# A change to a kernel

A Trainium2 kernel in raw Bass. Each change is traced through the code before it is run; then its result is given, and at the end why.

## The inputs

From the reference program:

~~~python
kernel_name = 'mk_gnn_ffn_d2_gnn_r8_5d7cdc'
~~~

The reference program's inputs, by name, type and shape:

~~~text
x: float32 [1250, 1024]
src: int32 [21250]
dst: int32 [21250]
L0_gnn_W_self0: float32 [1024, 1024]
L0_gnn_W_neigh0: float32 [1024, 1024]
L0_gnn_b0: float32 [1024]
L0_gnn_W_self1: float32 [1024, 1024]
L0_gnn_W_neigh1: float32 [1024, 1024]
L0_gnn_b1: float32 [1024]
L0_ffn_G1_R: float32 [1, 32, 4, 32]
L0_ffn_G2_R: float32 [4, 16, 1, 16]
L0_ffn_G1_I: float32 [1, 32, 4, 32]
L0_ffn_G2_I: float32 [4, 16, 1, 16]
L0_ffn_bias_real: float32 [512]
L0_ffn_bias_imag: float32 [512]
L1_gnn_W: float32 [1024, 1024]
L1_gnn_a: float32 [1, 2048]
L1_ffn_norm_weight: float32 [1024]
L1_ffn_router_weight: float32 [8, 1024]
L1_ffn_gate_up_weight: float32 [8, 704, 1024]
L1_ffn_down_weight: float32 [8, 1024, 352]
L1_ffn_residual_alpha: float32 []
~~~

## The kernel

This version passes the check below. Parts that the changes do not touch are left out, as marked.

~~~python
import numpy as np
import concourse.bass as bass
from concourse import mybir
from contextlib import ExitStack
F32 = mybir.dt.float32
F32R = mybir.dt.float32r
ALU = mybir.AluOpType
ACT = mybir.ActivationFunctionType
AX = mybir.AxisListType
N, P, D = 1250, 125, 1024
T, K, H = N // P, D // 128, D // 2
BASE = 16512
# ... lines 13 to 16 left out
WH_AT = RAW_AT + W_BYTES
WL_AT = WH_AT + W_BYTES
GH_AT = WL_AT + W_BYTES
GL_AT = GH_AT + G_BYTES
# ... lines 21 to 23 left out
HANDED_AT = CONST_AT - 5024
# ... lines 25 to 34 left out
class Consts:
# ... lines 36 to 44 left out
    def load_slice(self, eng, w, n):
        slot = n % self.SLOTS
        rows = w[n % K * 128:(n % K + 1) * 128, :]
# ... lines 48 to 56 stand in the diff
    def __init__(self, nc, const, ctx, weights, wh, wl, gh, gl, counts, scores):
        self.nc, self.const, self.weights = nc, const, weights
        self.wh, self.wl, self.gh, self.gl, self.scores = wh, wl, gh, gl, scores
# ... lines 60 to 63 left out
        local = Map(nc, RAW_AT, "dense")
# ... lines 65 to 68 left out
        self.x_own = local("x_own", [P, D])
# ... lines 70 to 72 left out
        local = Map(nc, self.unfold_at, "dense")
# ... lines 74 to 76 left out
        local = Map(nc, LOCAL_AT, "dense")
        self.counts = [counts, Map(nc, local.at, "dense")("counts", [P, T, P], F32R)]
# ... lines 79 to 88 left out
        local = Map(nc, GL_AT, "dense_ffn")
        local.at = GL_AT + G_BYTES - 6 * 4 * D
# ... lines 91 to 93 left out
        self.ffn_y = [local(f"y{u}", [P, D]) for u in range(2)]
    def load_slice(self, eng, n):
        self.const.load_slice(eng, self.weights[n // K], n)
class WeightSlices:
    def __init__(self, nc, d, name, index, before):
        sem = lambda s: nc.alloc_semaphore(f"{name}_{s}")
        self.d, self.index, self.before = d, index, before
        self.next_unfolded = index + 1 == d.UNFOLDED
        self.high, self.low, self.used = sem("w_high"), sem("w_low"), sem("w_used")
    def convert(self, act, k):
# ... lines 104 to 109 left out
        act.activation(d.wh[:, k, :], d.raw[:, n % d.SLOTS, :], ACT.Copy).then_inc(self.high, 1)
# ... lines 111 to 117 left out
    def split(self, dve, k):
        d, n = self.d, self.index * K + k
        dve.wait_ge(self.high, k + 1)
        dve.tensor_tensor(d.wl[:, k, :], d.raw[:, n % d.SLOTS, :], d.wh[:, k, :].bitcast(F32), ALU.subtract).then_inc(self.low, 1)
class Aggregate:
    def __init__(self, nc, d, name, index, before, xt_in, counts_by_src, counts_loaded, bias, residual, out):
        sem = lambda s: nc.alloc_semaphore(f"{name}_{s}")
        self.d, self.before, self.after = d, before, None
        if before is not None:
            before.after = self
        self.xt_in, self.counts_by_src, self.counts_loaded = xt_in, counts_by_src, counts_loaded
        self.bias, self.residual, self.out = bias, residual, out
# ... lines 130 to 132 left out
        self.x_loaded = sem("x_loaded")
# ... lines 134 to 138 left out
        self.mean_ready = sem("mean_ready")
# ... lines 140 to 153 stand in the diff
            u = (t + 1) % 2 if isinstance(t, int) else side
            if not first:
                if not isinstance(t, int) or t + 1 < T:
                    sp.wait_ge(self.agg_ready, 2 * t)
                    load_counts(sp, d.counts[u], self.counts_by_src, self.counts_loaded[u], t + 1)
# ... lines 159 to 166 left out
            if first:
                load_counts(sp, d.counts[1], self.counts_by_src, self.counts_loaded[1], 1)
            sp.dma_start(d.xt[1][:, :, :, :].bitcast(F32),
                         self.xt_in[bass.ds(t, 1), :, :, :, :].rearrange("o p a k n -> (o p) a k n")).then_inc(self.xt_loaded, 16)
            if self.residual is not None:
                if not first:
# ... lines 173 to 179 stand in the diff
        if self.before is None:
# ... lines 181 to 191 left out
    def gpsimd(self, pool):
# ... lines 193 to 197 left out
        def tile(t):
            for j in range(2):
# ... lines 200 to 206 stand in the diff
                    pool.tensor_tensor(d.mean[j][:, :], d.mean[j][:, :], d.x_own[:, cols], ALU.add).then_inc(self.mean_ready, 1)
# ... lines 208 to 214 left out
    def scalar(self, act):
# ... lines 216 to 223 left out
        def scale(t, u):
            act.wait_ge(self.y_ready, 2 * t)
            act.wait_ge(self.agg_ready, 2 * t + 2)
            for j in range(2):
                act.activation(d.mean[j][:, :], d.agg[u][j][0:P, :], ACT.Copy,
                               scale=d.dinv[:, bass.ds(t, 1)]).then_inc(self.mean_scaled, 1)
# ... lines 230 to 248 left out
    def add(self, dve, t, u):
        d = self.d
        for j in range(2):
# ... lines 252 to 258 stand in the diff
            self.w.split(dve, k)
        if self.before is not None:
            self.before.vector_tail(dve)
        self.w.split(dve, K - 1)
        if self.before is None:
# ... lines 264 to 270 left out
        self.add(dve, T - 1, 1)
# ... lines 272 to 278 stand in the diff
            for j in range(2):
                cols = slice(j * H, (j + 1) * H)
# ... lines 281 to 332 left out
class Project:
    def __init__(self, nc, d, name, index, before, rows, result, normalize=False, relu=False, xt_out=None,
                 bias=None, out=None, score_w=None, counts_ahead=None, unfold=None):
        sem = lambda s: nc.alloc_semaphore(f"{name}_{s}")
        self.d, self.before, self.after = d, before, None
        before.after = self
        self.rows, self.result, self.normalize, self.relu = rows, result, normalize, relu
# ... lines 340 to 342 left out
        self.x_loaded = [sem(f"x_loaded{u}") for u in range(2)]
# ... lines 344 to 364 left out
        if result == "residual":
            self.biased_ready = sem("biased_ready")
            self.y_ready = sem("y_ready")
            self.y_stored = [sem(f"y_stored{u}") for u in range(2)]
# ... lines 369 to 373 left out
    def xn_of(self, u):
# ... lines 375 to 381 stand in the diff
        eng.wait_ge(self.xt_low, T)
    def load(self, sp, t, u, pair):
# ... lines 384 to 390 left out
        else:
            sp.wait_ge(self.turned_ready, t - 1)
            if self.result == "residual":
# ... lines 394 to 400 stand in the diff
                     self.d.xt[u][:, :, :, :].bitcast(F32)).then_inc(self.xt_stored[u], 16)
    def sync(self, sp):
        def step(pair, u):
            self.load(sp, pair * 2 + (u + 2), u, pair + 1)
            if self.xt_out is not None:
# ... lines 406 to 434 left out
            pool.tensor_tensor(d.rstd[u][:, :], d.rstd[u][:, :], d.power[:, :], ALU.pow).then_inc(self.rstd_ready, 1)
# ... lines 436 to 442 stand in the diff
    def gpsimd(self, pool):
        if self.unfold is not None:
            self.unfold_all(pool)
        if self.result == "residual":
# ... lines 447 to 449 left out
        if self.normalize:
# ... lines 451 to 453 left out
            for u in range(2):
# ... lines 455 to 461 stand in the diff
# ... lines 462 to 466 left out
    def unfold_all(self, pool):
# ... lines 468 to 470 left out
        local = Map(self.d.nc, self.d.unfold_at, "unfold")
# ... lines 472 to 479 left out
        for part in range(2):
            pool.dma_start(first[:, part, :, :, :].rearrange("p k c b -> p k (c b)"),
                           train1[part].rearrange("(k p) n -> p k n", p=128)).then_inc(self.trains_loaded, 16)
            pool.dma_start(second[:, part, :, :].rearrange("p c e -> p (c e)"), train2[part]).then_inc(self.trains_loaded, 16)
# ... lines 484 to 487 left out
        with pool.Fori(0, KT) as k:
            done = [0]
            def then(ins):
                done[0] += 1
                ins.then_inc(self.unfold_step, 1)
                pool.wait_ge(self.unfold_step, steps * k + done[0])
# ... lines 494 to 506 left out
            for src, i, j in ((w_part[0], 0, 0), (w_part[0], 1, 1), (w_part[1], 0, 1), (minus, 1, 0)):
                pool.dma_start(w_out[bass.ds(k * 128 + i * H, 128), j * H:(j + 1) * H], src[:, :]).then_inc(self.unfold_stored, 16)
# ... lines 509 to 522 left out
    def result_high(self, act, t, u):
        d = self.d
        for j in range(2):
            if self.result == "residual":
                continue
            act.wait_ge(self.acc_ready, 2 * t + j + 1)
            act.activation(d.gh[0:P, bass.ds(t, 1), j * H:(j + 1) * H].rearrange("p o n -> p (o n)"),
                           d.own[u][j][0:P, :], ACT.Copy).then_inc(self.acc_high, 1)
# ... lines 531 to 537 stand in the diff
            self.before.scalar_scale_last(act)
# ... lines 539 to 544 left out
        self.turn_high(act, 1, 1, 0)
# ... lines 546 to 552 stand in the diff
                self.store_y(act, pair * 2 + u, u)
# ... lines 554 to 556 left out
        if self.after is None:
            self.scalar_tail(act)
    def scalar_tail(self, act):
        self.result_high(act, T - 1, 1)
# ... lines 561 to 567 stand in the diff
            dve.bn_stats(d.stats[u][:, 6 * j:6 * j + 6], d.x[u][:, j * H:(j + 1) * H]).then_inc(self.stats_ready, 1)
        dve.wait_ge(self.stats_ready, 2 * t + 2)
        dve.memset(d.waits[:, :], 0.0)
        dve.bn_aggr(d.moments[u][:, :], d.stats[u][:, :]).then_inc(self.moments_ready, 1)
    def apply(self, dve, t, u):
        d = self.d
        if not self.normalize:
            return
        dve.wait_ge(self.rstd_ready, t + 1)
        if self.result == "residual":
            if isinstance(t, int) and t == 0:
                dve.wait_ge(self.before.agg_ready, 2 * T)
            else:
                dve.wait_ge(self.turned_ready, t)
        dve.tensor_scalar(self.xn_of(u)[:, :], d.x[u][:, :], d.moments[u][:, 0:1], d.rstd[u][:, 0:1],
                          ALU.subtract, ALU.mult).then_inc(self.xn_ready, 1)
# ... lines 584 to 596 left out
    def result_of(self, dve, t, u, pair):
        d = self.d
        for j in range(2):
            cols = slice(j * H, (j + 1) * H)
            if self.result == "residual":
# ... lines 602 to 608 stand in the diff
                if self.result == "scores":
                    for c in range(2):
                        dve.wait_ge(self.scored, 4 * t)
                        dve.tensor_tensor_reduce(d.products[j][:, c, :], d.own[u][j][0:P, :], d.att_row[:, c, cols],
                                                 1.0, 0.0, ALU.mult, ALU.add,
# ... lines 614 to 616 left out
                dve.tensor_tensor(low, d.own[u][j][0:P, :], high.bitcast(F32), ALU.subtract).then_inc(self.acc_free, 1)
# ... lines 618 to 648 left out
    def turn(self, pe, t, u, pair):
        d = self.d
# ... lines 651 to 657 stand in the diff
            pe.wait_ge(self.xt_low, t)
        for k in range(K):
            ins = pe.transpose(d.turned[k // 4][:, k % 4, :], self.xn_of(u)[:, k * 128:(k + 1) * 128], d.ident)
            if k == K - 1:
                ins.then_inc(self.turned_ready, 1)
    def tensor(self, pe):
# ... lines 664 to 680 left out
        def products(t, u, j, first):
            if not first:
                pe.wait_ge(self.y_ready if self.result == "residual" else self.acc_free, 2 * t + j - 3)
# ... lines 684 to 688 left out
        def products_last():
            pe.wait_ge(self.y_ready if self.result == "residual" else self.acc_free, 2 * T - 4)
# ... lines 691 to 756 left out
CHUNKS = 168
STEP = 4
RING = 16
COLUMNS = CHUNKS + STEP
NONE = 2047
CLOSE = 8
WINDOW = 50
WINDOWS = N // WINDOW
WQ = WINDOW * T
WINDOW_SLOT = [0, 1, 0, 1, 2]
def count_project_phase(nc, name, const, edges_dst_chunks, edges_src_cols, edges_dst_cols, first_w, next_w, rows, xt_out,
# ... lines 768 to 773 left out
    with ExitStack() as ctx:
        ps = lambda s, shape: ctx.enter_context(nc.psum_tensor(f"{name}_{s}", shape, F32))
        local = Map(nc, RAW_AT, name)
        hot_row = local("hot_row", [128, RING, WQ], F16)
        hot_column = local("hot_column", [128, RING, P + 3], F16)
        local.at = max(local.at, RAW_AT + 4 * D * (const.SLOTS + 1))
        by_dst_last = Map(nc, local.at, name)("by_dst_last", [P, N])
        row_in = [local(f"row_in{i}", [128, COLUMNS]) for i in range(3)]
        iota = local("iota", [128, WQ], F16)
        base = local("base", [128, WINDOWS])
        row_no = local("row_no", [128, COLUMNS])
        column_no = local("column_no", [128, COLUMNS])
        bounds = local("bounds", [1, WINDOWS], I32)
# ... lines 787 to 794 left out
        by_dst = local("by_dst", [P, N])
        assert local.at <= WH_AT, local.at
        local = Map(nc, LOCAL_AT, name)
        xt = [local(f"xt{u}", [128, 2, K, P], F32R) for u in range(2)]
        by_src = [local(f"by_src{u}", [P, T, P], F32R) for u in range(2)]
# ... lines 800 to 803 left out
        local = Map(nc, GH_AT, name)
        iota_i = local("iota_i", [128, WQ], I32)
        base_i = local("base_i", [128, WINDOWS], I32)
        chunks_i = local("chunks_i", [CHUNKS // 2, 2, EDGE_TILE], I32)
        src_i = local("src_i", [128, COLUMNS], I32)
        dst_i = local("dst_i", [128, COLUMNS], I32)
        chunks_f = local("chunks_f", [CHUNKS // 2, 2, EDGE_TILE])
        src = local("src", [128, COLUMNS])
        dst = local("dst", [128, COLUMNS])
        tile_no = [local(f"tile_no{i}", [128, COLUMNS]) for i in range(2)]
        least, most = local("least", [CHUNKS // 2, 2]), local("most", [CHUNKS // 2, 2])
        least_row, most_row = local("least_row", [WINDOWS, CHUNKS]), local("most_row", [WINDOWS, CHUNKS])
        below_last_i, after_first_i = local("below_last_i", [WINDOWS, CHUNKS], I32), local("after_first_i", [WINDOWS, CHUNKS], I32)
        below_last, after_first = local("below_last", [WINDOWS, CHUNKS]), local("after_first", [WINDOWS, CHUNKS])
        node_i = local("node_i", [WINDOWS, 2], I32)
        node = local("node", [WINDOWS, 2])
        begun, inside = local("begun", [WINDOWS, CHUNKS]), local("inside", [WINDOWS, CHUNKS])
        first_of, last_of = local("first_of", [WINDOWS, CHUNKS]), local("last_of", [WINDOWS, CHUNKS])
        first, after, last, packed = (local(s, [WINDOWS, 1]) for s in ("first", "after", "last", "packed"))
        assert local.at <= GH_AT + row_nine, local.at
        w_raw = Map(nc, GL_AT, name)("w_raw", [128, K, D])
        ident = const.ident
        counted = [ps(f"counted{b}", [128, 512]) for b in range(2)]
# ... lines 827 to 840 left out
        packed_up = sem("packed_up")
        bounds_ready = sem("bounds_ready")
        x_loaded = [sem(f"x_loaded{u}") for u in range(2)]
# ... lines 844 to 861 left out
        dst_stored = sem("dst_stored")
        src_stored = [sem(f"src_stored{u}") for u in range(2)]
        deg_ready = sem("deg_ready")
        deg_step = sem("deg_step")
        w_high = sem("w_high")
        w_low = sem("w_low")
        fixed = lambda t: isinstance(t, int)
# ... lines 869 to 877 left out
        def window_of(eng, v, q):
            w = eng.value_load(bounds[0:1, bass.ds(q * 5 + v, 1)], min_val=256, max_val=CHUNKS * 256 + CHUNKS - 1)
            return w & 255, w >> 8
        block = ctx.enter_context(nc.Block())
# ... lines 882 to 896 stand in the diff
                             xt[u][:, :, :, :].bitcast(F32)).then_inc(xt_stored[u], 16)
                if not fixed(t) or t + 2 < T:
                    sp.wait_ge(turned_ready, t + 1)
                    load_x(t + 2, u)
# ... lines 901 to 907 stand in the diff
            sp.dma_start(src_i[:, :], edges_src_cols).then_inc(cols_loaded, 16)
            sp.dma_start(dst_i[:, :], edges_dst_cols).then_inc(cols_loaded, 16)
            for t in range(2):
                load_x(t, t)
            tiles(sp, step)
            store_by_dst(T - 1)
        @block.gpsimd
        def _(pool):
            pool.iota(const.square[:, :], pattern=[[1, 128]], base=0, channel_multiplier=-1).then_inc(const_made, 1)
            pool.memset(const.power[:, :], -0.5).then_inc(const_made, 1)
            pool.memset(const.eps[:, :], 1e-5).then_inc(const_made, 1)
            pool.iota(below_last_i[:, :], pattern=[[1, 2], [2, CHUNKS // 2]], base=1 - CHUNKS, channel_multiplier=0).then_inc(made, 1)
            pool.iota(after_first_i[:, :], pattern=[[1, 2], [2, CHUNKS // 2]], base=1, channel_multiplier=0).then_inc(made, 1)
            pool.iota(node_i[:, :], pattern=[[WINDOW, 2]], base=0, channel_multiplier=WINDOW).then_inc(made, 1)
            pool.iota(iota_i[:, :], pattern=[[1, WQ]], base=0, channel_multiplier=0).then_inc(made, 1)
            pool.iota(base_i[:, :], pattern=[[WQ, WINDOWS]], base=0, channel_multiplier=0).then_inc(made, 1)
# ... lines 924 to 929 left out
            def degree(t, u):
# ... lines 931 to 933 left out
                pool.tensor_tensor(const.dinv[:, bass.ds(t, 1)], deg_two[u][:, :], deg_parts[u][:, 2:3], ALU.add).then_inc(deg_ready, 1)
# ... lines 935 to 944 left out
        def _(act):
            def turn(t, u, q):
                act.wait_ge(turned_ready, t + 1)
                if not (fixed(t) and t < 2):
                    act.wait_ge(acc_ready, 2 * t - 2)
                    act.wait_ge(xt_stored[u], 16 * q)
                for r in range(2):
                    act.activation(xt[u][:, 0, 4 * r:4 * r + 4, :], turned[r][:, :, :], ACT.Copy).then_inc(xt_high, 1)
            def evict(v, q):
# ... lines 954 to 960 stand in the diff
                    ins.then_inc(by_src_ready, 1)
            def round_of(t, u, q, r):
                k0, kn = ROUNDS[r]
# ... lines 964 to 970 stand in the diff
                               ACT.Copy, accum_out=deg_parts[u][:, r:r + 1]).then_inc(by_dst_ready, 1)
            def high(t, j):
                act.wait_ge(acc_ready, 2 * t + j + 1)
                act.activation(gh[0:P, bass.ds(t, 1), j * H:(j + 1) * H].rearrange("p o n -> p (o n)"),
# ... lines 975 to 1013 left out
            for i in range(W_PARTS):
                ks = slice(i * K // W_PARTS, (i + 1) * K // W_PARTS)
                act.dma_start(w_raw[:, ks, :], parts[:, ks, :]).then_inc(w_loaded[i], 16)
            for k in range(K):
# ... lines 1018 to 1021 left out
                act.activation(wh[:, k, :], w_raw[:, k, :], ACT.Copy).then_inc(w_high, 1)
            tiles(act, step)
        @block.vector
        def _(dve):
            n = [0]
            def then(ins, wait=True):
                n[0] += 1
                ins.then_inc(step_done, 1)
                if wait:
                    dve.wait_ge(step_done, n[0])
# ... lines 1032 to 1038 stand in the diff
                dve.memset(waits[:, :], 0.0)
                dve.bn_aggr(moments[u][:, :], stats[u][:, :]).then_inc(moments_ready, 1)
            def apply(t, u):
                dve.wait_ge(rstd_ready, t + 1)
                dve.tensor_scalar(x[u][:, :], x[u][:, :], moments[u][:, 0:1], rstd[u][:, 0:1],
                                  ALU.subtract, ALU.mult).then_inc(xn_ready, 1)
            def turn(t, u):
                for r in range(2):
                    dve.wait_ge(xt_high, 2 * t + r + 1)
                    ins = dve.tensor_tensor(xt[u][:, 1, 4 * r:4 * r + 4, :], turned[r][:, :, :],
                                            xt[u][:, 0, 4 * r:4 * r + 4, :].bitcast(F32), ALU.subtract)
                ins.then_inc(xt_low, 1)
            def low(t, j):
                dve.wait_ge(acc_high, 2 * t + j + 1)
                part = lambda g: g[0:P, bass.ds(t, 1), j * H:(j + 1) * H].rearrange("p o n -> p (o n)")
                dve.tensor_tensor(part(gl), acc[j][0:P, :], part(gh).bitcast(F32), ALU.subtract).then_inc(acc_free, 1)
            def rows_in(v, w):
                dve.tensor_scalar(row_in[WINDOW_SLOT[v]][:, :], row_no[:, :], base[:, bass.ds(w, 1)], None,
                                  ALU.subtract).then_inc(row_in_ready, 1)
            def hots(v, q):
# ... lines 1059 to 1062 left out
                with dve.Fori(begin, end, STEP) as c:
                    quarter = dve.snap(dve.snap(done) & (RING - STEP))
                    dve.wait_ge(hot_free, dve.snap(done) + STEP)
                    columns, rows = hot_column[:, bass.ds(quarter, STEP), :], hot_row[:, bass.ds(quarter, STEP), :]
                    of_column, of_row = column_no[:, bass.ds(c, STEP)], rows_of[:, bass.ds(c, STEP)]
                    for h in range(STEP):
                        dve.tensor_scalar(columns[:, h, 0:P], iota[:, 0:P], of_column[:, h:h + 1], None, ALU.is_equal)
                        dve.tensor_scalar(rows[:, h, :], iota[:, :], of_row[:, h:h + 1], None, ALU.is_equal).then_inc(hot_ready, 1)
# ... lines 1071 to 1073 left out
            def step(t, u, q):
# ... lines 1075 to 1091 left out
                low(t, 1)
# ... lines 1093 to 1098 stand in the diff
            dve.wait_ge(chunks_loaded, 16)
# ... lines 1100 to 1104 left out
            then(dve.tensor_copy(after_first[:, :], after_first_i[:, :]), False)
# ... lines 1106 to 1111 stand in the diff
            then(dve.tensor_scalar(begun[:, :], least_row[:, :], node[:, 1:2], None, ALU.is_lt))
            then(dve.scalar_tensor_tensor(inside[:, :], most_row[:, :], node[:, 0:1], begun[:, :], ALU.is_ge, ALU.mult))
            then(dve.tensor_tensor(first_of[:, :], below_last[:, :], inside[:, :], ALU.mult), False)
            then(dve.tensor_tensor(last_of[:, :], after_first[:, :], inside[:, :], ALU.mult))
            then(dve.tensor_reduce(first[:, :], first_of[:, :], AX.X, ALU.min), False)
            then(dve.tensor_reduce(last[:, :], last_of[:, :], AX.X, ALU.max))
            then(dve.tensor_scalar(first[:, :], first[:, :], float(CHUNKS - 1), None, ALU.add))
# ... lines 1119 to 1124 stand in the diff
            then(dve.tensor_scalar(tile_no[1][:, :], src[:, :], float(P), None, ALU.is_ge))
            for k in range(2, T):
                then(dve.scalar_tensor_tensor(tile_no[k % 2][:, :], src[:, :], float(k * P), tile_no[1 - k % 2][:, :], ALU.is_ge, ALU.add))
# ... lines 1128 to 1149 stand in the diff
            hots(0, 0)
# ... lines 1151 to 1156 left out
        def _(pe):
            pe.wait_ge(consts, 2)
            pe.sem_inc(hot_free, RING)
            done = pe.alloc_register(f"{name}_hot_used")
            pe.reg_mov(done, 0)
            def turn(t, u):
                pe.wait_ge(xn_ready, t + 1)
                pe.wait_ge(xt_low, t)
                for k in range(K):
                    ins = pe.transpose(turned[k // 4][:, k % 4, :], x[u][:, k * 128:(k + 1) * 128], ident[0:P, 0:P])
                ins.then_inc(turned_ready, 1)
            def count(v, q):
# ... lines 1169 to 1173 left out
                with pe.Fori(begin, end, STEP):
                    quarter = pe.snap(pe.snap(done) & (RING - STEP))
                    columns, rows = hot_column[:, bass.ds(quarter, STEP), :], hot_row[:, bass.ds(quarter, STEP), :]
                    pe.wait_ge(hot_ready, pe.snap(done) + STEP)
# ... lines 1178 to 1249 left out
            pe.matmul(counted[1][0:1, 0:WINDOWS], packed[:, :], ident[0:WINDOWS, 0:WINDOWS], start=True, stop=True).then_inc(packed_up, 1)
            turn(0, 0)
            pe.wait_ge(bounds_ready, 1)
            tiles(pe, step)
    def stored_rows(eng):
        for u in range(2):
# ... lines 1256 to 1263 stand in the diff
    EXPERTS = 8
# ... lines 1265 to 1268 left out
    with ExitStack() as ctx:
        ps = lambda s, shape: ctx.enter_context(nc.psum_tensor(f"{name}_{s}", shape, F32))
        local = Map(nc, RAW_AT, name)
        counts = [local(f"counts{u}", [P, T, P]) for u in range(2)]
# ... lines 1273 to 1283 left out
        local = Map(nc, LOCAL_AT, name)
        token = [local(f"token{u}", [P, D]) for u in range(2)]
# ... lines 1286 to 1310 left out
        counts_loaded = [sem(f"counts_loaded{u}") for u in range(2)]
        x_loaded = [sem(f"x_loaded{u}") for u in range(2)]
# ... lines 1313 to 1338 left out
        base_stored = [sem(f"base_stored{u}") for u in range(2)]
        token_stored = [sem(f"token_stored{u}") for u in range(2)]
# ... lines 1341 to 1348 left out
        fixed = lambda t: isinstance(t, int)
        block = ctx.enter_context(nc.Block())
        @block.sync
        def _(sp):
# ... lines 1353 to 1364 stand in the diff
                    load_counts(t + 3, 1 - u)
                if not (fixed(t) and t == 0):
                    finish(t - 1, 1 - u, q + u - 1)
# ... lines 1368 to 1376 stand in the diff
                load_x(t, t)
            sp.wait_ge(weight_ready, 1)
            load_counts(2, 0)
# ... lines 1380 to 1387 stand in the diff
        @block.gpsimd
        def _(pool):
            pool.iota(square[:, :], pattern=[[1, P]], base=0, channel_multiplier=-1).then_inc(made, 1)
# ... lines 1391 to 1403 left out
            def step(t, u, q):
                done = [0]
                def then(ins):
                    done[0] += 1
                    ins.then_inc(pool_step, 1)
                    pool.wait_ge(pool_step, 8 * t + done[0])
# ... lines 1410 to 1430 left out
        def _(act):
# ... lines 1432 to 1443 left out
            def turn(t):
                act.wait_ge(turned_ready, t + 1)
                act.wait_ge(logit_ready, t)
                for r in range(2):
                    ins = act.activation(token_t[:, 4 * r:4 * r + 4, :], turned[r], ACT.Copy)
                ins.then_inc(token_t_ready, 1)
# ... lines 1450 to 1502 left out
        def _(dve):
# ... lines 1504 to 1506 left out
            def edge_leaky(t, u):
                dve.wait_ge(z_ready, t + 1)
                dve.wait_ge(weight_ready, t)
# ... lines 1510 to 1516 stand in the diff
                dve.wait_ge(ph_ready, t + 1)
                dve.tensor_tensor(pl[u][:, :, :], weight[:, :, :], ph[u][:, :, :].bitcast(F32), ALU.subtract).then_inc(pl_ready, 1)
            def step(t, u, q):
# ... lines 1520 to 1525 left out
# ... lines 1526 to 1532 stand in the diff
# ... lines 1533 to 1537 left out
                dve.memset(waits[:, :], 0.0)
# ... lines 1539 to 1545 stand in the diff
                if ahead:
# ... lines 1547 to 1554 left out
        def _(pe):
# ... lines 1556 to 1576 left out
            def turn(t, u):
                pe.wait_ge(token_ready, t + 1)
                pe.wait_ge(token_t_ready, t)
                pe.wait_ge(logit_read, t)
                for k in range(K):
                    ins = pe.transpose(turned[k // 4][:, k % 4, :], token[u][:, k * 128:(k + 1) * 128], ident[:, :])
                ins.then_inc(turned_ready, 1)
# ... lines 1584 to 1638 left out
def route_phase(nc, name, buffers, logits, alpha, gate_up_t, down_t):
    sem = lambda s: nc.alloc_semaphore(f"{name}_{s}")
    E = EXPERTS
    with ExitStack() as ctx:
        ps = lambda s, shape: ctx.enter_context(nc.psum_tensor(f"{name}_{s}", shape, F32))
        local = Map(nc, buffers.place.at, name)
# ... lines 1645 to 1710 left out
        w_high = sem("w_high")
# ... lines 1712 to 1767 left out
            def then(ins, wait=True):
                n[0] += 1
                ins.then_inc(step, 1)
                if wait:
                    dve.wait_ge(step, n[0])
# ... lines 1773 to 1858 left out
def expert_phase(nc, name, buffers, tokens, gate_up_t, down_t, out):
    sem = lambda s: nc.alloc_semaphore(f"{name}_{s}")
    E, KU, W2 = EXPERTS, K, 2 * HID
    with ExitStack() as ctx:
        ps = lambda s, shape: ctx.enter_context(nc.psum_tensor(f"{name}_{s}", shape, F32))
        local = buffers.place
# ... lines 1865 to 1888 left out
        w_high = sem("w_high")
# ... lines 1890 to 1952 left out
        def _(act):
            def split(e, side, p):
                ups, downs = PIECES[p]
                act.wait_ge(raw_loaded[p], 16 * PIECE_LOADS[p] * e)
                if ups:
                    ins = act.activation(up_w[:, side, 0, slice(*ups), :], up_raw[:, slice(*ups), :], ACT.Copy)
                for d in downs:
                    ins = act.activation(down_w[:, side, 0, d, :], down_raw[:, d, :], ACT.Copy)
                ins.then_inc(w_high, 1)
# ... lines 1962 to 2011 left out
        def _(dve):
            def split(e, side, p):
                ups, downs = PIECES[p]
                dve.wait_ge(w_high, 4 * e + (p - 3))
                if ups:
                    ks = slice(*ups)
                    ins = dve.tensor_tensor(up_w[:, side, 1, ks, :], up_raw[:, ks, :], up_w[:, side, 0, ks, :].bitcast(F32), ALU.subtract)
                for d in downs:
                    ins = dve.tensor_tensor(down_w[:, side, 1, d, :], down_raw[:, d, :], down_w[:, side, 0, d, :].bitcast(F32), ALU.subtract)
                ins.then_inc(w_ready, 1)
# ... lines 2022 to 2068 left out
        def _(pe):
            def turn_x(i):
                pe.wait_ge(gathered, 16 * i + 16)
                def turn(side):
                    for k in range(K):
                        ins = pe.transpose(turned[k // 4][:, k % 4, :], x[:, side, k * 128:(k + 1) * 128], ident[:, :])
                    ins.then_inc(x_turned, 1)
# ... lines 2076 to 2121 left out
def gnn_ffn_gnn_moe_kernel(nc, x, edges_src_cols, edges_dst_cols, edges_dst_chunks, w_self0, w_neigh0, bias0,
                           w_self1, w_neigh1, bias1, train1, train2, ffn_bias, att_w, att_a, norm_w, router_t,
                           gate_up_t, down_t, alpha, out):
    dram = lambda name, shape, dt=F32: nc.dram_tensor(name, shape, dt, kind="Internal").ap()
    counts_by_src = dram("counts_by_src", [T, P, T, P])
    counts_by_dst = dram("counts_by_dst", [T, P, T, P])
# ... lines 2128 to 2133 left out
    tokens = dram("tokens", [N, D])
    logits = dram("logits", [P, T, EXPERTS])
    place = lambda name, shape, dt, at: nc.alloc_sbuf_tensor_at(name, shape, dt, offset=BASE + at)
    wh = place("wh", [128, K, D], F32R, WH_AT)
    wl = place("wl", [128, K, D], F32R, WL_AT)
    gh = place("gh", [128, T, DG], F32R, GH_AT)
    gl = place("gl", [128, T, DG], F32R, GL_AT)
    counts = place("counts", [P, T, P], F32R, HANDED_AT)
    scores = place("scores", [P, T, 2], F32, HANDED_AT)
    counts_loaded = [[nc.alloc_semaphore(f"counts_loaded{i}{u}") for u in range(2)] for i in range(2)]
# ... lines 2144 to 2146 left out
    before = nc.snapshot_sems()
# ... lines 2148 to 2154 left out
    before = nc.snapshot_sems()
# ... lines 2156 to 2163 left out
def _layout(inputs):
    a = {k: np.asarray(v) for k, v in inputs.items()}
    pad = np.full(COLUMNS * EDGE_TILE - a["src"].shape[0], NONE, a["src"].dtype)
    src = np.concatenate([a["src"], pad])
    dst = np.concatenate([a["dst"], pad])
# ... lines 2169 to 2199 left out
~~~

## The check

Each version is built for the chip and then run in the instruction-level simulator with its race detector on. The run must end, and the outputs must be finite and agree with the reference within bounds. A version can fail by a data race, a semaphore race, a deadlock, NaN or inf, wrong values, a read of memory that it has not written, or a refusal by the build. The simulator fills memory that was never written with NaN and refuses most reads of bytes that still belong to an earlier tile.

## Change 1, to the kernel above

~~~diff
--- before.py
+++ after.py
@@ -48,9 +48,12 @@
         eng.dma_start(self.raw[:, slot, :], rows).then_inc(self.raw_loaded[slot], 16)
 def node_rows(x, t):
     return x[bass.ds(t * P, P), :]
+LANDED = 32
+def move_rows(eng, to, rows, landed):
+    for part in (slice(0, 112), slice(112, P)):
+        eng.dma_start(to[part], rows[part]).then_inc(landed, 16)
 def load_counts(eng, counts, counts_by_src, done, t):
-    eng.dma_start(counts[:, :, :].bitcast(F32),
-                  counts_by_src[bass.ds(t, 1), :, :, :].rearrange("o s k d -> (o s) k d")).then_inc(done, 16)
+    move_rows(eng, counts[:, :, :].bitcast(F32), counts_by_src[bass.ds(t, 1), :, :, :].rearrange("o s k d -> (o s) k d"), done)
 class Dense:
     SLOTS = Consts.SLOTS
     UNFOLDED = 3
@@ -140,14 +143,14 @@
         self.y_ready = sem("y_ready")
         self.y_stored = sem("y_stored")
     def out_stored(self, eng, t):
-        eng.wait_ge(self.y_stored, 16 * (t + 1))
+        eng.wait_ge(self.y_stored, LANDED * (t + 1))
     def banks_free(self, eng, u):
         eng.wait_ge(self.y_ready, 2 * (T - 1 + u))
     def turned_free(self, eng):
         eng.wait_ge(self.mean_scaled, 2 * (T - 1))
     def store(self, sp, t):
         sp.wait_ge(self.y_ready, 2 * t + 2)
-        sp.dma_start(node_rows(self.out, t), self.d.y[:, :]).then_inc(self.y_stored, 16)
+        move_rows(sp, node_rows(self.out, t), self.d.y[:, :], self.y_stored)
     def sync(self, sp):
         d = self.d
         def loads_of(t, first, side=None):
@@ -173,7 +176,7 @@
                     sp.wait_ge(self.mean_ready, 2 * t)
                 else:
                     sp.wait_ge(self.before.unfold_stored, 64 * (H // 128))
-                sp.dma_start(d.x_own[:, :], node_rows(self.residual, t)).then_inc(self.x_loaded, 16)
+                move_rows(sp, d.x_own[:, :], node_rows(self.residual, t), self.x_loaded)
         store = lambda t: self.store(sp, t)
         loads_of(0, True)
         loads_of(1, False)
@@ -200,7 +203,7 @@
                 cols = slice(j * H, (j + 1) * H)
                 if self.residual is not None:
                     if j == 0:
-                        pool.wait_ge(self.x_loaded, 16 * t + 16)
+                        pool.wait_ge(self.x_loaded, LANDED * t + LANDED)
                         pool.tensor_tensor(d.x_own[:, :], d.x_own[:, :], d.bias_row[:, :], ALU.add).then_inc(self.x_biased, 1)
                         pool.wait_ge(self.x_biased, t + 1)
                     pool.wait_ge(self.mean_scaled, 2 * t + j + 1)
@@ -252,7 +255,7 @@
             dve.wait_ge(self.mean_ready, 2 * t + j + 1)
             if j == 0:
                 dve.wait_ge(self.own_ready, 2 * t + 2)
-                dve.wait_ge(self.y_stored, 16 * t)
+                dve.wait_ge(self.y_stored, LANDED * t)
             dve.tensor_tensor(d.y[:, j * H:(j + 1) * H], d.own[u][j][0:P, :], d.mean[j][:, :], ALU.add).then_inc(self.y_ready, 1)
     def vector(self, dve):
         for k in range(K - 1):
@@ -272,7 +275,7 @@
     def tensor(self, pe):
         d = self.d
         def neighbours(t, u, first, pair=None):
-            pe.wait_ge(self.counts_loaded[u], 16 * (t // 2 if pair is None else pair) + 16)
+            pe.wait_ge(self.counts_loaded[u], LANDED * (t // 2 if pair is None else pair) + LANDED)
             ahead = first and u == 0 and self.before is not None
             if ahead:
                 pe.wait_ge(self.before.acc_free, 2 * T - 2)
@@ -375,7 +378,7 @@
         return self.d.xn if self.result == "residual" else self.d.x[u]
     def out_stored(self, eng, t):
         u, pair = (t % 2, t // 2) if isinstance(t, int) else t
-        eng.wait_ge(self.y_stored[u], 16 * pair + 16)
+        eng.wait_ge(self.y_stored[u], LANDED * pair + LANDED)
     def banks_free(self, eng, u):
         eng.wait_ge(self.y_ready, 2 * (T - 1 + u))
     def turned_free(self, eng):
@@ -394,7 +397,7 @@
                 sp.wait_ge(self.biased_ready, t - 1)
             if isinstance(self.before, Project):
                 self.before.out_stored(sp, (u, pair))
-        sp.dma_start(self.d.x[u][:, :], node_rows(self.rows, t)).then_inc(self.x_loaded[u], 16)
+        move_rows(sp, self.d.x[u][:, :], node_rows(self.rows, t), self.x_loaded[u])
     def store_xt(self, sp, t, u):
         sp.wait_ge(self.xt_low, t + 1)
         sp.dma_start(self.xt_out[bass.ds(t, 1), :, :, :, :].rearrange("o p a k n -> (o p) a k n"),
@@ -436,7 +439,7 @@
     def bias_of(self, pool, t, u, pair):
         d = self.d
         if self.result == "residual":
-            pool.wait_ge(self.x_loaded[u], pair * 16 + 16)
+            pool.wait_ge(self.x_loaded[u], pair * LANDED + LANDED)
             if not (isinstance(pair, int) and pair == 0):
                 pool.wait_ge(self.y_ready, 2 * t - 2)
             pool.tensor_tensor(d.biased[u][:, :], d.x[u][:, :], d.ffn_bias[:, :], ALU.add).then_inc(self.biased_ready, 1)
@@ -455,7 +458,7 @@
                 self.rstd_of(pool, 2 + u, u)
                 self.bias_of(pool, 2 + u, u, 1)
             if self.after is not None:
-                pool.wait_ge(self.before.y_stored, 16 * T)
+                pool.wait_ge(self.before.y_stored, LANDED * T)
                 pool.dma_start(self.d.att_row[:, :, :].rearrange("p c n -> p (c n)"),
                                self.after.score_w.broadcast_to([P, 2 * D])).then_inc(self.after.extra, 16)
             with pool.Fori(2, T // 2) as pair:
@@ -531,7 +534,7 @@
     def store_y(self, act, t, u):
         if self.result == "residual":
             act.wait_ge(self.y_ready, 2 * t + 2)
-            act.dma_start(node_rows(self.out, t), self.d.ffn_y[u][:, :]).then_inc(self.y_stored[u], 16)
+            move_rows(act, node_rows(self.out, t), self.d.ffn_y[u][:, :], self.y_stored[u])
     def scalar(self, act):
         d = self.d
         if isinstance(self.before, Aggregate):
@@ -546,7 +549,7 @@
         self.w.refill(act, K - 1)
         if self.result == "scores":
             for u in range(2):
-                act.wait_ge(self.before.y_stored[u], 16 * (T // 2))
+                act.wait_ge(self.before.y_stored[u], LANDED * (T // 2))
         self.result_high(act, 0, 0)
         with act.Fori(0, T // 2 - 1) as pair:
             for u in range(2):
@@ -561,7 +564,7 @@
         self.store_y(act, T - 1, 1)
     def stats_of(self, dve, t, u, pair):
         d = self.d
-        dve.wait_ge(self.x_loaded[u], 16 * (pair + 1))
+        dve.wait_ge(self.x_loaded[u], LANDED * (pair + 1))
         if not self.normalize:
             return
         for j in range(2):
@@ -602,7 +605,7 @@
                 dve.wait_ge(self.acc_ready, 2 * t + j + 1)
                 if j == 0:
                     dve.wait_ge(self.biased_ready, t + 1)
-                    dve.wait_ge(self.y_stored[u], 16 * pair)
+                    dve.wait_ge(self.y_stored[u], LANDED * pair)
                 dve.tensor_tensor(d.ffn_y[u][:, cols], d.own[u][j][0:P, :], d.biased[u][:, cols], ALU.add).then_inc(self.y_ready, 1)
             else:
                 dve.wait_ge(self.acc_high, 2 * t + j + 1)
@@ -651,7 +654,7 @@
         if self.normalize:
             pe.wait_ge(self.xn_ready, t + 1)
         else:
-            pe.wait_ge(self.x_loaded[u], 16 * (pair + 1))
+            pe.wait_ge(self.x_loaded[u], LANDED * (pair + 1))
         if isinstance(t, int) and t == 0:
             self.before.turned_free(pe)
         else:
@@ -882,15 +885,15 @@
         @block.sync
         def _(sp):
             def load_x(t, u):
-                sp.dma_start(x[u][:, :], node_rows(rows, t)).then_inc(x_loaded[u], 16)
+                move_rows(sp, x[u][:, :], node_rows(rows, t), x_loaded[u])
             def store_by_src(t, u, q):
                 sp.wait_ge(by_src_ready, parts_done(u, q))
-                sp.dma_start(counts_by_src[bass.ds(t, 1), :, :, :].rearrange("o s k d -> (o s) k d"),
-                             by_src[u][:, :, :].bitcast(F32)).then_inc(src_stored[u], 16)
+                move_rows(sp, counts_by_src[bass.ds(t, 1), :, :, :].rearrange("o s k d -> (o s) k d"),
+                          by_src[u][:, :, :].bitcast(F32), src_stored[u])
             def store_by_dst(t):
                 sp.wait_ge(by_dst_ready, 3 * t + 3)
-                sp.dma_start(counts_by_dst[:, :, bass.ds(t, 1), :].rearrange("t d o s -> d (t o) s"),
-                             (by_dst_last if fixed(t) and t == T - 1 else by_dst)[:, :].rearrange("d (t s) -> d t s", s=P)).then_inc(dst_stored, 16)
+                move_rows(sp, counts_by_dst[:, :, bass.ds(t, 1), :].rearrange("t d o s -> d (t o) s"),
+                          (by_dst_last if fixed(t) and t == T - 1 else by_dst)[:, :].rearrange("d (t s) -> d t s", s=P), dst_stored)
             def step(t, u, q):
                 sp.wait_ge(xt_low, t + 1)
                 sp.dma_start(xt_out[bass.ds(t, 1), :, :, :, :].rearrange("o p a k n -> (o p) a k n"),
@@ -901,7 +904,7 @@
                 if not (fixed(t) and t == 0):
                     store_by_dst(t - 1)
                 if fixed(t) and t == T - 1:
-                    sp.wait_ge(src_stored[0], 16 * (T // 2 - 1))
+                    sp.wait_ge(src_stored[0], LANDED * (T // 2 - 1))
                     load_counts(sp, *counts_ahead, 0)
                 store_by_src(t, u, q)
             sp.dma_start(chunks_i[:, :, :], edges_dst_chunks).then_inc(chunks_loaded, 16)
@@ -954,7 +957,7 @@
                 act.wait_ge(counted_ready, q * 5 + (v + 1))
                 for n, (u, d0, at, dn) in enumerate(PARTS[v]):
                     if (v, n) in ((0, 0), (2, 1)) and not (fixed(q) and q == 0):
-                        act.wait_ge(src_stored[u], 16 * q)
+                        act.wait_ge(src_stored[u], LANDED * q)
                         act.wait_ge(round_ready, 6 * q - (3 if u == 0 else 0))
                     ins = act.activation(by_src[u][:, :, d0:d0 + dn],
                                          counted[v % 2][0:P, at * T:(at + dn) * T].rearrange("b (d a) -> b a d", a=T), ACT.Copy)
@@ -964,7 +967,7 @@
                 act.wait_ge(round_ready, 3 * t + r + 1)
                 last = fixed(t) and t == T - 1
                 if r == 0 and not last and not (fixed(t) and t == 0):
-                    act.wait_ge(dst_stored, 16 * t)
+                    act.wait_ge(dst_stored, LANDED * t)
                 if r == 0 and not (fixed(t) and t < 2):
                     act.wait_ge(deg_ready, t - 1)
                 act.activation((by_dst_last if last else by_dst)[:, k0 * P:(k0 + kn) * P], count_turned[(u + r) % 2][0:P, 0:kn * P],
@@ -1032,7 +1035,7 @@
             done = dve.alloc_register(f"{name}_hot_made")
             dve.reg_mov(done, 0)
             def stats_of(t, u, q):
-                dve.wait_ge(x_loaded[u], 16 * (q + 1))
+                dve.wait_ge(x_loaded[u], LANDED * (q + 1))
                 for j in range(2):
                     dve.bn_stats(stats[u][:, 6 * j:6 * j + 6], x[u][:, j * H:(j + 1) * H]).then_inc(stats_ready, 1)
                 dve.wait_ge(stats_ready, 2 * t + 2)
@@ -1093,6 +1096,9 @@
                 if ahead:
                     apply(t + 2, u)
             need = lambda count: dve.wait_ge(step_done, count)
+            def split(k):
+                dve.wait_ge(w_high, k + 1)
+                dve.tensor_tensor(wl[:, k, :], w_raw[:, k, :], wh[:, k, :].bitcast(F32), ALU.subtract).then_inc(w_low, 1)
             dve.wait_ge(const_made, 1)
             dve.tensor_scalar(ident[:, :], const.square[:, :], 0.0, None, ALU.is_equal).then_inc(consts, 1)
             dve.memset(zeros[:, :], 0.0).then_inc(consts, 1)
@@ -1106,6 +1112,7 @@
             then(dve.tensor_copy(node[:, :], node_i[:, :]), False)
             then(dve.tensor_copy(iota[:, :], iota_i[:, :]), False)
             then(dve.tensor_copy(base[:, :], base_i[:, :]), False)
+            stats_of(0, 0, 0)
             dve.wait_ge(ends_up, 4)
             then(dve.tensor_copy(least_row[:, :], count_turned[0][0:WINDOWS, 0:CHUNKS]), False)
             then(dve.tensor_copy(most_row[:, :], count_turned[1][0:WINDOWS, 0:CHUNKS]))
@@ -1119,6 +1126,18 @@
             then(dve.tensor_scalar(after[:, :], first[:, :], 1.0, None, ALU.add))
             then(dve.tensor_tensor(last[:, :], last[:, :], after[:, :], ALU.max))
             dve.scalar_tensor_tensor(packed[:, :], last[:, :], 256.0, first[:, :], ALU.mult, ALU.add).then_inc(packed_ready, 1)
+            apply(0, 0)
+            dve.wait_ge(packed_up, 1)
+            dve.tensor_copy(bounds[:, :], counted[1][0:1, 0:WINDOWS]).then_inc(bounds_ready, 1)
+            split(0)
+            split(1)
+            stats_of(1, 1, 0)
+            turn(0, 0)
+            split(2)
+            split(3)
+            apply(1, 1)
+            for k in range(4, K):
+                split(k)
             dve.wait_ge(cols_loaded, 32)
             then(dve.tensor_copy(src[:, :], src_i[:, :]), False)
             then(dve.tensor_copy(dst[:, :], dst_i[:, :]))
@@ -1128,22 +1147,6 @@
             last_tile = tile_no[(T - 1) % 2]
             then(dve.scalar_tensor_tensor(column_no[:, :], last_tile[:, :], -float(P), src[:, :], ALU.mult, ALU.add), False)
             then(dve.scalar_tensor_tensor(row_no[:, :], dst[:, :], float(T), last_tile[:, :], ALU.mult, ALU.add), False)
-            def split(k):
-                dve.wait_ge(w_high, k + 1)
-                dve.tensor_tensor(wl[:, k, :], w_raw[:, k, :], wh[:, k, :].bitcast(F32), ALU.subtract).then_inc(w_low, 1)
-            stats_of(0, 0, 0)
-            dve.wait_ge(packed_up, 1)
-            dve.tensor_copy(bounds[:, :], counted[1][0:1, 0:WINDOWS]).then_inc(bounds_ready, 1)
-            split(0)
-            split(1)
-            apply(0, 0)
-            stats_of(1, 1, 0)
-            split(2)
-            split(3)
-            turn(0, 0)
-            apply(1, 1)
-            for k in range(4, K):
-                split(k)
             need(n[0])
             dve.wait_ge(bounds_ready, 1)
             rows_in(0, 0)
@@ -1256,8 +1259,8 @@
             eng.wait_ge(xt_stored[u], 16 * (T // 2))
     def stored_counts(eng):
         for u in range(2):
-            eng.wait_ge(src_stored[u], 16 * (T // 2))
-        eng.wait_ge(dst_stored, 16 * T)
+            eng.wait_ge(src_stored[u], LANDED * (T // 2))
+        eng.wait_ge(dst_stored, LANDED * T)
     return stored_rows, stored_counts
 def attention_phase(nc, name, rows, counts_by_dst, scores, norm_w, router_t, gh, gl, base, tokens, logits):
     sem = lambda s: nc.alloc_semaphore(f"{name}_{s}")
@@ -1353,12 +1356,12 @@
             sp.dma_start(nw_row[:, :], norm_w.broadcast_to([P, D])).then_inc(once, 16)
             sp.dma_start(router[:, :, :], router_t.rearrange("p (k e) -> p k e", e=EXPERTS)).then_inc(once, 16)
             def load_counts(t, u):
-                sp.dma_start(counts[u][:, :, :], counts_by_dst[bass.ds(t, 1), :, :, :].rearrange("o d k s -> (o d) k s")).then_inc(counts_loaded[u], 16)
+                move_rows(sp, counts[u][:, :, :], counts_by_dst[bass.ds(t, 1), :, :, :].rearrange("o d k s -> (o d) k s"), counts_loaded[u])
             def load_x(t, u):
-                sp.dma_start(x[u][:, :], node_rows(rows, t)).then_inc(x_loaded[u], 16)
+                move_rows(sp, x[u][:, :], node_rows(rows, t), x_loaded[u])
             def store_token(t, u):
                 sp.wait_ge(token_ready, t + 1)
-                sp.dma_start(node_rows(tokens, t), token[u][:, :]).then_inc(token_stored[u], 16)
+                move_rows(sp, node_rows(tokens, t), token[u][:, :], token_stored[u])
             def step(t, u, q):
                 if not fixed(t) or t + 3 < T:
                     sp.wait_ge(weight_ready, t + 2)
@@ -1368,9 +1371,9 @@
             def finish(t, u, q):
                 store_token(t, u)
                 sp.wait_ge(base_ready, t + 1)
-                sp.dma_start(node_rows(base, t), x[u][:, :]).then_inc(base_stored[u], 16)
+                move_rows(sp, node_rows(base, t), x[u][:, :], base_stored[u])
                 if not fixed(t) or t + 2 < T:
-                    sp.wait_ge(base_stored[u], 16 * q + 16)
+                    sp.wait_ge(base_stored[u], LANDED * q + LANDED)
                     load_x(t + 2, u)
             for t in range(2):
                 load_counts(t, t)
@@ -1380,8 +1383,8 @@
             tiles(sp, step)
             finish(T - 1, 1, T // 2 - 1)
             for u in range(2):
-                sp.wait_ge(token_stored[u], 16 * (T // 2))
-                sp.wait_ge(base_stored[u], 16 * (T // 2))
+                sp.wait_ge(token_stored[u], LANDED * (T // 2))
+                sp.wait_ge(base_stored[u], LANDED * (T // 2))
             sp.wait_ge(logit_read, T)
             sp.dma_start(logits, logit_rows[:, :, :]).then_inc(once, 16)
             sp.wait_ge(once, 48)
@@ -1510,7 +1513,7 @@
                 dve.scalar_tensor_tensor(e[:, :, :], z[u][:, :, :], 0.1, z[u][:, :, :], ALU.mult, ALU.max).then_inc(leaky_ready, 1)
             def edge_weight(t, u, q):
                 dve.wait_ge(e_ready, t + 1)
-                dve.wait_ge(counts_loaded[u], 16 * q + 16)
+                dve.wait_ge(counts_loaded[u], LANDED * q + LANDED)
                 dve.wait_ge(pl_ready, t)
                 dve.scalar_tensor_tensor(weight[:, :, :], e[:, :, :], LARGEST, counts[u][:, :, :], ALU.min, ALU.mult).then_inc(weight_ready, 1)
             def edge_low(t, u):
@@ -1526,7 +1529,7 @@
                 dve.reciprocal(rtotal[u][:, :], total[u][:, :]).then_inc(rtotal_ready, 1)
                 if ahead:
                     edge_weight(t + 2, u, q + 1)
-                dve.wait_ge(x_loaded[u], 16 * q + 16)
+                dve.wait_ge(x_loaded[u], LANDED * q + LANDED)
                 dve.wait_ge(exp_ready, t + 1)
                 dve.scalar_tensor_tensor(x[u][:, :], low[:, :], -1.0, x[u][:, :], ALU.add, ALU.add).then_inc(elu_ready, 1)
                 dve.wait_ge(elu_ready, t + 1)
@@ -1539,7 +1542,7 @@
                 dve.bn_aggr(moments[u][:, :], stats[u][:, :]).then_inc(moments_ready, 1)
                 dve.wait_ge(moments_ready, t + 1)
                 if not (fixed(t) and t < 2):
-                    dve.wait_ge(token_stored[u], 16 * q)
+                    dve.wait_ge(token_stored[u], LANDED * q)
                     dve.wait_ge(turned_ready, t - 1)
                 dve.scalar_tensor_tensor(token[u][:, :], x[u][:, :], moments[u][:, 0:1], nw_row[:, :],
                                          ALU.subtract, ALU.mult).then_inc(centred_ready, 1)
~~~

### Trace

1. The hunks in diff order:
   - `move_rows` and `LANDED = 32` are new, and module `load_counts` uses `move_rows`.
   - `Aggregate`: the `y` store, the `x_own` load, and waits on `y_stored`, `x_loaded` and `counts_loaded`.
   - `Project`: the `x[u]` load, the `ffn_y[u]` store, and waits on `x_loaded[u]`, `y_stored[u]` and the preceding `Aggregate`'s `y_stored`.
   - Count phase: `load_x`, `store_by_src`, `store_by_dst`, and waits on `x_loaded`, `src_stored` and `dst_stored`.
   - Count phase vector setup: `split` is defined earlier. `stats_of(0,0,0)`, `apply(0,0)`, the `bounds` copy, the splits and `turn(0,0)` move ahead of the `src`/`dst` arithmetic.
   - `stored_counts` and the attention phase: loads, stores and waits on `counts_loaded`, `x_loaded`, `base_stored` and `token_stored`.

2. Coverage of `move_rows`. P = 125, so the slices are 0:112 (112 rows) and 112:125 (13 rows), which cover each row once. Both sides are sliced on dim 0. For `store_by_dst`, dim 0 of the rearranged DRAM side is d and dim 0 of `by_dst` is also d, so rows match. A node tile starts at t·125, and its second part starts 112 rows later. Partition 112 is a DMA operand start, not an engine operand. The Trainium skill's DMA page asks that partitions come from dim 0, and they do.

3. Counts of increments. Each part adds 16, so one move adds 32. The 13-row part may run on 13 engines; the DMA page says the sequencer writes the remainder, so its total is still 16. Two DMAs sharing a semaphore could mislead a wait for 16, but the waits ask for the sum of both. `x_loaded[u]` in the count phase is 32 at q = 0, 96 at q = 2 and 160 at q = 4, matching `LANDED * (q + 1)`.

4. Can a later move fill an earlier threshold? In the count phase `load_x(t + 2, u)` follows `turned_ready >= t + 1`. That follows `apply`, which follows the statistics wait, so the old total was already complete. In `Aggregate`, vector waits for `y_stored >= 32t` before writing y of tile t, so store t starts only after t full moves. The `ffn_y[u]` store is held by `LANDED * pair` in the same way. Attention reloads x after `base_stored[u] >= 32q + 32`, and its token writer waits 32q. These close.

5. `dst_stored` and `src_stored`. ACT waits 32t before writing `by_dst` for t = 1..8. At t = 9 it uses `by_dst_last` and skips that wait, so stores 8 and 9 may overlap, but the final wait is 320, the full sum. For `src_stored[0]` the wait at t = 9 is 32·4 = 128 although five moves may be issued by then. Move q = 4 needs `by_src[0]` refilled, and `evict` waits 32·4 before refilling. Four moves had landed by then, so tile 0 is in DRAM before it is loaded ahead.

6. Unconverted thresholds. `xt_stored` keeps 16 and its store is still one DMA. `cols_loaded` 32 is two plain loads, `once` 48 is three, and `unfold_stored` is untouched. `att_row` remains one load on `extra`. Every printed wait on a converted semaphore uses `LANDED`. Any further wait would be in left-out lines.

7. Vector setup order, first part. `stats_of(0,0,0)` needs `x_loaded[0] >= 32`; SP issues `load_x(0, 0)` in its preamble with no printed wait on vector before it. It waits on `stats_ready` before `bn_aggr`. `apply(0,0)` needs `rstd_ready >= 1`, whose moments input is now made earlier. The pool's wait list there is left out. `packed` is issued before `apply`, and `packed_up` is waited before `counted[1]` is read.

8. Does `turn(0,0)` before `split(2)` deadlock? PE does the packed matmul, then `turn(0,0)`, needing `xn_ready >= 1`. Vector gave that before waiting for `packed_up`. PE then raises `turned_ready` and ACT raises `xt_high`. ACT's wh conversions depend on `w_loaded` and need no low half in the printed lines. Wherever ACT's `turn` sits among its eight conversions, `split(0)` and `split(1)` need only `w_high` 1 and 2. `turn(0,0)` then needs `xt_high` 1 and 2, and none of these needs `split(2)`. The cycle closes as absent.

9. Data in that order. `turn(0,0)` reads `turned[r]` and the high half after each `xt_high`, then raises `xt_low` to 1. PE's next `turn` waits for that, so the banks are not rewritten early. `apply(1,1)` writes `x[1]` after `stats_of(1,1,0)` and after `rstd_ready >= 2`. `split(k)` reads `w_raw` at GL_AT and writes wl at WL_AT; the moved arithmetic reads scratch at GH_AT and writes `row_no` and `column_no` in the RAW area. Those regions are separate.

10. A lifetime question: `src`, `dst` and `tile_no` live in GH_AT scratch, and ACT's `high(t, j)` later writes gh there. Formerly the arithmetic preceded every split, so `w_low` ordered it before the products. Now all eight splits come first. Can `high` overwrite this scratch while vector still reads it? ACT needs `acc_ready >= 1` from PE. If PE or ACT meets window 0 first, the chain is: the arithmetic ends, `need(n[0])` passes, `rows_in(0,0)` and `hots(0,0)` run, `hot_ready` rises, PE counts, and `counted_ready` reaches ACT. The step bodies of PE and ACT are left out, so their order within tile 0 is not visible. `hots(0,0)` ahead of the tile loop fits counting as the opening work of a tile. The printed lines establish no path that bypasses it, so this stays a risk and not a finding.

11. Completion inside the moved arithmetic. `cols_loaded >= 32` precedes the `src` and `dst` copies. The dst copy waits for both through `step_done`, and the `tile_no` chain waits each step. `need(n[0])` covers the two final unwaited writes as well as `iota` and `base`. `n[0]` counts only `then` calls, and the moved blocks use their own semaphores, so the numbering holds.

12. Weighing. The split moves agree in rows, totals and reuse order. The new vector order has no visible cycle. The riskiest new access is the late read of GH scratch against `high(0, j)`. It is closed by `need(n[0])` and `pe.wait_ge(hot_ready, ...)` if counting leads the tile. The forecast is a pass, with a data race as the main alternative.

Verdict before the run: it passes the check (chance of passing: 73 in 100).

### Result

The version failed with a data race.

~~~text
RaceCondition: Single-core race (core 0)
WRITE(gh_51) without proper synchronization with prior op READ(neigh0_src_i_94) which is DVE instruction #44, but this WRITE is only synchronized with DVE instructions through #43.
Prior Instruction I-724 : DVE TensorCopy wait:S[neigh0_cols_loaded]>=32 out=[dt.float32@neigh0_src_97_set:[[172, 128], [1, 172]]] in=[dt.int32@neigh0_src_i_94_set:[[172, 128], [1, 172]]]  update:S[neigh0_step_done]++1
Current Instruction I-409 : ACT Activation wait:S[neigh0_acc_ready]>=2 out=[dt.float32r@gh_51_set+512:[[10260, 125], [1, 512]]] in=[dt.float32@neigh0_acc1_set:[[512, 125], [1, 512]], 0, 1, 0] func=ActivationFunctionType.Copy  update:S[neigh0_acc_high]++1
~~~

## Trying a fix

Step 10 names this hazard: `high(0, 1)`, at `acc_ready` 2, writes `gh` over `src_i`. Its ordering reaches DVE #43, the last `split`, not copy #44. The last four splits must follow `need(n[0])`, so `w_low` again covers every moved scratch read.

~~~diff
--- before.py
+++ after.py
@@ -1137,6 +1137,4 @@
             split(3)
             apply(1, 1)
-            for k in range(4, K):
-                split(k)
             dve.wait_ge(cols_loaded, 32)
             then(dve.tensor_copy(src[:, :], src_i[:, :]), False)
@@ -1149,4 +1147,6 @@
             then(dve.scalar_tensor_tensor(row_no[:, :], dst[:, :], float(T), last_tile[:, :], ALU.mult, ALU.add), False)
             need(n[0])
+            for k in range(4, K):
+                split(k)
             dve.wait_ge(bounds_ready, 1)
             rows_in(0, 0)
~~~

The eighth `w_low` now follows completion of all moved arithmetic, and the message shows that the `gh` write is ordered behind the last split. No count changes: `split` does not touch `step_done`. The arithmetic needs only `cols_loaded`, whose loads SP issues first, so a new deadlock is unlikely. The remaining risk is a later race hidden by this one, perhaps from a left-out wait on a doubled semaphore. A pass is likely. Chance of passing: 85 in 100.

The patched version passed the check.

The patched version was not run on a chip. The patch cures the fault but keeps `split(4)` to `split(7)` behind the arithmetic, which gives up that part of the move. "must follow `need(n[0])`" is too strong: the last `split` behind the reads would likely do. The diff puts `split(7)` directly before copy #44, so #43 is this split, and its one increment is on `w_low`; that PE is the engine that waits for it rests on left-out lines. SP issues `chunks_i` before `src_i`.

## Why change 1 failed

`high` waits only on `acc_ready`, so the reads of the shared bytes have to lie ahead of an increment on which `acc_ready`, or an earlier wait of ACT, depends. Before the change they stood above every `split`, and a PE product that waited for `w_low` likely followed them.

The Trainium skill's architecture page says that engines run in parallel and that unsynchronised access to the same memory is a real hazard. A chip could therefore read overwritten edge sources if ACT wins.

The trace in hindsight. Step 10 asked the right question and left it as a risk, but it leaned on a chain in which tile 0 opens with counting. No printed line makes `acc_ready` depend on `hot_ready`, and the message shows that this write was not ordered by it: `hot_ready` is raised only behind copy #44, and the order stops at #43. What was printed is `act.wait_ge(acc_ready, 2 * t + j + 1)` as the only wait of `high`, and copies issued after the last `then_inc(w_low, 1)`. Step 10 itself stated that `w_low` had been the order before the change; with the copies behind all eight splits that order was gone, which should have turned the risk into the forecast.

Step 12 forecasts a pass on that condition. In the failing version `need(n[0])` holds only DVE and what waits for its later work, and `hot_ready` holds PE only where PE counts. Step 11 checked completion only within the vector stream. Step 10 named `src`, `dst` and `tile_no` as GH scratch but not `src_i` and `dst_i`, which share the region.

Step 9 says that the moved arithmetic writes `row_no` and `column_no`, but it also writes `src`, `dst` and `tile_no` in GH scratch, and the step compares the regions only with those of `split`, not with `gh`. The patched version keeps the scratch where it is and puts the last four splits after its final read.

To carry over. When accesses to scratch that shares bytes with a later buffer are moved past the instruction whose semaphore released that buffer's writer, follow the writer's wait, or an earlier wait on its engine, back to an increment that shows the moved accesses complete. A wait on the reader's own engine does not by itself order the writer.
